# A change to a kernel

A Trainium2 kernel in Tile for eight cores. Each change is traced through the code before it is run; then its result is given, and at the end why.

## The inputs

From the reference program:

~~~python
kernel_name = 'mk_adj_preln_d1_adj_r2_568cc6'
_drawn_inputs = setup_float32
def setup_float32(seed: int=0):
    np.random.seed(seed)
    _w = jnp.asarray
    def _rec_inputs():
        import jax
        import jax.numpy as jnp
        _gk = jax.random.key(0)
        x = 7.22e-05 + 1 * jax.random.normal(jax.random.fold_in(_gk, 1), (4096, 256), jnp.float32)
        _a = jax.random.bernoulli(jax.random.fold_in(_gk, 2), 0.000488281, (4096, 4096))
        _a = jnp.logical_or(_a, jnp.eye(4096, dtype=bool))
        _af = _a.astype(jnp.float32)
        _af = _af * jax.random.uniform(jax.random.fold_in(_gk, 3), (4096, 4096), jnp.float32, 0.05, 1)
        adj = _af
        return (x, adj)
    x, adj = _rec_inputs()
    def _L0_gnn_setup():
        import jax, jax.numpy as jnp
        import numpy as np
        N = 8192
        F_IN = 256
        F_OUT = 256
        key = jax.random.key(0)
        k = jax.random.split(key, 6)
        h = jax.random.normal(k[0], (N, F_IN), dtype=jnp.float32)
        adj = jax.random.uniform(k[1], (N, N), dtype=jnp.float32)
        W_neigh = jax.random.normal(k[2], (F_OUT, F_IN), dtype=jnp.float32) * (1.0 / np.sqrt(F_IN))
        b_neigh = jax.random.normal(k[3], (F_OUT,), dtype=jnp.float32) * 0.01
        W_self = jax.random.normal(k[4], (F_OUT, F_IN), dtype=jnp.float32) * (1.0 / np.sqrt(F_IN))
        b_self = jax.random.normal(k[5], (F_OUT,), dtype=jnp.float32) * 0.01
        return {'h': h, 'adj': adj, 'W_neigh': W_neigh, 'b_neigh': b_neigh, 'W_self': W_self, 'b_self': b_self}
    _L0_gnn_all = _L0_gnn_setup()
    _L0_gnn_in = {k: v for k, v in _L0_gnn_all.items() if k in ('W_neigh', 'b_neigh', 'W_self', 'b_self')}
    del _L0_gnn_all
    return {'x': x, 'adj': adj, 'L0_gnn_W_neigh': _L0_gnn_in['W_neigh'], 'L0_gnn_b_neigh': _L0_gnn_in['b_neigh'], 'L0_gnn_W_self': _L0_gnn_in['W_self'], 'L0_gnn_b_self': _L0_gnn_in['b_self']}
def setup_float32(seed=0):
    import zlib
    import numpy as np
    out = dict(_drawn_inputs(seed))
    spreads = {}
    factors = {'L0_gnn_b_neigh': 8.0, 'L0_gnn_b_self': 8.0}
    for name, (base, spread) in spreads.items():
        noise = np.random.default_rng([zlib.crc32(name.encode()), seed]).standard_normal(out[name].shape)
        drawn = base * np.exp(spread * noise) if base else spread * noise
        out[name] = jnp.asarray(drawn.astype(out[name].dtype))
    for name, factor in factors.items():
        out[name] = (out[name] * factor).astype(out[name].dtype)
    return out
def setup_inputs():
    return {k: jnp.asarray(v).astype(jnp.bfloat16) for k, v in setup_float32(0).items()}
~~~

## The kernel

This version passes the check below.

~~~python
import concourse.bass as bass
import concourse.tile as tile
from concourse import mybir
from concourse.libnrt import PhysicalAddress, get_dma_mask_from_physical, logical_to_physical_core_id
from concourse.masks import make_identity
BF = mybir.dt.bfloat16
F32 = mybir.dt.float32
I32 = mybir.dt.int32
ALU = mybir.AluOpType
ACTF = mybir.ActivationFunctionType
ENG = mybir.EngineType
NR = 8
ND = 4
F = 256
RPC = 512
NB = RPC // 128
GW = 258
PW = 258
SYNC = mybir.DependencyInfo(mybir.DependencyClass.Sync, mybir.DependencyReason.DATA)
def input_shard_spec():
    return {"x": (("core_a", "core_b", "hbm"), None), "adj": (None, "core_a")}
def phys_of(arm, rank):
    base = arm.logical - arm.logical % NR
    return logical_to_physical_core_id(base + rank, arm.node_id_4 & 1, trn_type="TRN2")
def kernel(tc, ins, outs):
    nc = tc.nc
    x, adj = ins["x"], ins["adj"]
    wn, bn = ins["L0_gnn_W_neigh"], ins["L0_gnn_b_neigh"]
    ws, bs = ins["L0_gnn_W_self"], ins["L0_gnn_b_self"]
    out = outs[0]
    with (
        tc.sbuf_pool(name="const", bufs=1) as cp,
        tc.sbuf_pool(name="work", bufs=2) as wp,
        tc.psum_pool(name="pacc", bufs=4) as pacc,
        tc.psum_pool(name="pt", bufs=2) as ptp,
        tc.psum_pool(name="pm", bufs=2) as pmp,
        tc.manual_schedule(engines={ENG.PE, ENG.Activation, ENG.DVE, ENG.Pool, ENG.SP}),
    ):
        xk = cp.tile([128, NB, F], BF, name="xk")
        xv = x.rearrange("(I m e) f -> I m (e f)", I=2, e=2)
        wnat = [cp.tile([128, 2, F], BF, name=f"wnat{w}") for w in range(2)]
        nc.sync.dma_start(out=xk[:, 0], in_=xv[0, :, 0:F])
        nc.scalar.dma_start(out=wnat[0][:], in_=wn.rearrange("(b p) f -> p b f", p=128))
        nc.sync.dma_start(out=xk[:, 1], in_=xv[0, :, F:2 * F])
        A = [[[cp.tile([128, 8, cols], BF, name=f"A{h}{I}{c}") for c in range(RPC // cols)] for I in range(2)]
             for h, cols in enumerate((RPC // 2, RPC))]
        for arm in tc.SwitchCoreId([ENG.SP]):
            rank = arm.logical % NR
            for h in range(2):
                for I in range(2):
                    row = (rank if h else (rank + ND) % NR) * RPC + 256 * I
                    for c, a in enumerate(A[h][I]):
                        cols = a.shape[2]
                        for p in range(ND):
                            col = p * RPC + c * cols
                            nc.sync.dma_start(out=a[32 * p:32 * p + 32], in_=adj[row:row + 256, col:col + cols].rearrange("(r g) k -> r g k", g=8))
        warm = cp.tile([128, 512], BF, name="warm")
        nc.vector.memset(warm[:], 0.0)
        idb = cp.tile([128, 128], BF, name="idb")
        make_identity(nc, idb[:])
        nc.gpsimd.dma_start(out=xk[:, 2:4].rearrange("p e f -> p (e f)"), in_=xv[1])
        b2 = cp.tile([128, 2, F], BF, name="b2")
        GO = cp.tile([128, NB, GW], BF, name="GO")
        nc.gpsimd.memset(GO[:, :, F:GW], 1.0)
        nc.gpsimd.dma_start(out=wnat[1][:], in_=ws.rearrange("(b p) f -> p b f", p=128))
        nc.gpsimd.dma_start(out=b2[:, 0], in_=bn.rearrange("(o f) -> o f", o=1).broadcast_to([128, F]))
        nc.gpsimd.dma_start(out=b2[:, 1], in_=bs.rearrange("(o f) -> o f", o=1).broadcast_to([128, F]))
        PS = [cp.tile([128, PW], BF, name=f"PS{j}") for j in range(NB)]
        deg = cp.tile([128, NB], F32, name="deg")
        tiny = cp.tile([128, 1], F32, name="tiny")
        epst = cp.tile([128, 1], F32, name="epst")
        nc.vector.memset(epst[:], 1e-5)
        nc.scalar.activation(tiny[:], epst[:], ACTF.Sqrt)
        pwarm = pacc.tile([128, 512], F32, name="pwarm", tag="acc")
        def keep_warm(n, cols=512):
            for _ in range(n):
                nc.tensor.matmul(pwarm[:, 0:cols], lhsT=warm[:, 0:128], rhs=warm[:, 0:cols], start=True, stop=True)
        keep_warm(5)
        stats = cp.tile([128, NB, 6], F32, name="stats")
        mv = cp.tile([128, NB, 2], F32, name="mv")
        rstd = cp.tile([128, NB], F32, name="rstd")
        h = cp.tile([128, NB, F], BF, name="h")
        def stat(i):
            nc.vector.bn_stats(out=stats[:, i], in_=xk[:, i])
        def aggregate(i):
            nc.vector.bn_aggr(out=mv[:, i], in_=stats[:, i])
        def center(i):
            nc.vector.tensor_scalar(out=h[:, i], in0=xk[:, i], scalar1=mv[:, i, 0:1], scalar2=0.0, op0=ALU.subtract, op1=ALU.max)
        def deviation(i):
            nc.scalar.activation(rstd[:, i:i + 1], mv[:, i, 1:2], ACTF.Sqrt, bias=epst[:], scale=1.0)
        def reciprocal_std(i):
            nc.vector.reciprocal(rstd[:, i:i + 1], rstd[:, i:i + 1])
        wT = [cp.tile([128, 2, F], BF, name=f"wT{w}") for w in range(2)]
        def w_transpose(w):
            for fh in range(2):
                pw = pacc.tile([128, F], BF, name="pw", tag="acc")
                for ob in range(2):
                    nc.tensor.transpose(pw[:, ob * 128:(ob + 1) * 128], wnat[w][:, ob, fh * 128:(fh + 1) * 128], idb[:])
                nc.scalar.copy(wT[w][:, fh], pw[:])
        hT = cp.tile([128, 2, NB, 128], BF, name="hT")
        def h_transpose(i, evac=nc.scalar.copy):
            ph = ptp.tile([128, 2, 128], BF, name="ph", tag="t")
            for fh in range(2):
                nc.tensor.transpose(ph[:, fh], h[:, i, fh * 128:(fh + 1) * 128], idb[:])
            evac(hT[:, :, i], ph[:])
        def project(i, w, dst, pool=pmp, tag="m"):
            pg = pool.tile([128, F], F32, name="pg", tag=tag)
            for fh in range(2):
                nc.tensor.matmul(pg[:], lhsT=hT[:, fh, i], rhs=wT[w][:, fh], start=(fh == 0), stop=(fh == 1))
            nc.scalar.activation(dst, pg[:], ACTF.Copy, scale=rstd[:, i:i + 1])
        GM = [cp.tile([128, 4, GW], BF, name=f"GM{i}") for i in range(NB)]
        PT = [cp.tile([128, PW], BF, name=f"PT{j}") for j in range(NB)]
        OB = [[cp.tile([128, NR // n, F], BF, name=f"OB{j}{D}") for D in range(n)] for j, n in enumerate((1, 1, 1, 2))]
        with tc.collective(replica_groups=[list(range(NR))], shared_outs=[o[:] for o in GM + PT + sum(OB, [])], sems=NB + 2 + NB + 1 + 1) as cc:
            arrived_g, arrived_pt = cc.sems[0:NB], cc.sems[NB:NB + 2]
            arrived_ob = [cc.sems[6:7], cc.sems[7:8], cc.sems[8:9], cc.sems[9:11]]
            sent = cc.sems[11]
            def send_g(i):
                for arm in tc.SwitchCoreId([ENG.Pool]):
                    rank = arm.logical % NR
                    P = rank % ND
                    there = [PhysicalAddress.from_phys(phys_of(arm, rank - P + q)) for q in range(ND)]
                    def piece(u):
                        return ([GO[32 * u:32 * u + 32, i]],
                                [bass.Dst(GM[i][32 * P:32 * P + 32, u], rid=pa.rid, pnc=pa.pnc, write_sem=arrived_g[i].sem) for pa in there])
                    cc.remote_dma_fused([bass.RemoteDMATransfer(dma_engine_mask=0xFFFF, pieces=[piece(u) for u in range(4)])], local_sem=sent)
            AT = [[cp.tile([128, 8, 128], I32, name=f"AT{h}{i}") for i in range(NB)] for h in range(2)]
            def transpose_adj(h, i, I):
                parts = A[h][i // 2]
                src = parts[I if len(parts) == 2 else 0][:].bitcast(I32).rearrange("p (g e) (w c) -> p e w g c", e=2, c=32)[:, i % 2]
                if len(parts) == 1:
                    src = src[:, 4 * I:4 * I + 4]
                nc.vector.transpose(AT[h][i][:, 4 * I:4 * I + 4].rearrange("p w (r g) -> p w g r", g=4), src)
            selft = cp.tile([128, NB, F], F32, name="selft")
            def project_self(i):
                project(i, 1, selft[:, i], *((pmp, "m") if i >= 2 else (pacc, "acc")))
            stat(0)
            aggregate(0)
            deviation(0)
            center(0)
            w_transpose(0)
            stat(1)
            aggregate(1)
            h_transpose(0, nc.vector.tensor_copy)
            keep_warm(3, 128)
            reciprocal_std(0)
            center(1)
            deviation(1)
            project(0, 0, GO[:, 0, 0:F])
            send_g(0)
            stat(2)
            aggregate(2)
            h_transpose(1, nc.vector.tensor_copy)
            w_transpose(1)
            center(2)
            reciprocal_std(1)
            project(1, 0, GO[:, 1, 0:F])
            send_g(1)
            deviation(2)
            stat(3)
            h_transpose(2, nc.vector.tensor_copy)
            aggregate(3)
            center(3)
            reciprocal_std(2)
            project_self(0)
            project(2, 0, GO[:, 2, 0:F])
            send_g(2)
            transpose_adj(0, 0, 0)
            h_transpose(3)
            deviation(3)
            project_self(1)
            project_self(2)
            transpose_adj(0, 1, 0)
            reciprocal_std(3)
            for j, I in ((0, 1), (1, 1), (2, 0), (3, 0), (2, 1), (3, 1)):
                transpose_adj(0, j, I)
            for i in range(NB):
                cc.wait_inc(arrived_g[i], 64, acquire=[GM[i][:]])
            def mm(acc, h, j, i, first, last, cols=(0, GW - 1)):
                for u in range(4):
                    lw = AT[h][j][:, 4 * (i // 2) + u].bitcast(BF).rearrange("p (r e) -> p r e", e=2)[:, :, i % 2]
                    nc.tensor.matmul(acc[:], lhsT=lw, rhs=GM[i][:, u, cols[0]:cols[1]], start=(first and u == 0), stop=(last and u == 3))
            def send_partial(j):
                for arm in tc.SwitchCoreId([ENG.Pool]):
                    rank = arm.logical % NR
                    p1 = phys_of(arm, rank ^ ND)
                    pa = PhysicalAddress.from_phys(p1)
                    cc.remote_dma(PT[j][:], PS[j][:], remote_sem=arrived_pt[j // 2], pid=pa.pnc, routing_id=pa.rid, dma_engine_mask=get_dma_mask_from_physical(arm.pa.phys, p1), local_sem=sent)
            def partial(j, acc):
                nc.scalar.copy(PS[j][:, 0:F], acc[:, 0:F])
                d, hi, lo = deg[:, j:j + 1], PS[j][:, F:F + 1], PS[j][:, F + 1:F + 2]
                nc.scalar.activation(d, acc[:, F:F + 1], ACTF.Identity, bias=epst[:], scale=1.0)
                nc.scalar.copy(hi, d)
                nc.scalar.activation(lo, hi, ACTF.Identity, bias=d, scale=-1.0)
                send_partial(j)
            acc = [pacc.tile([128, GW - 1], F32, name="acc", tag="acc") for _ in range(2)]
            for i in range(NB):
                for j in range(2):
                    mm(acc[j], 0, j, i, i == 0, i == NB - 1)
                    if i == 0 and j == 0:
                        project(3, 0, GO[:, 3, 0:F])
                        send_g(3)
                        bsum = cp.tile([128, F], F32, name="bsum")
                        xb = cp.tile([128, NB, F], F32, name="xb")
                        nc.gpsimd.tensor_tensor(out=bsum[:], in0=b2[:, 0], in1=b2[:, 1], op=ALU.add)
                        for b in range(NB):
                            nc.gpsimd.tensor_tensor(out=xb[:, b], in0=xk[:, b], in1=bsum[:], op=ALU.add)
                if i == 1:
                    project_self(3)
            partial(0, acc[0])
            partial(1, acc[1])
            acc = [pacc.tile([128, GW - 1], F32, name="acc", tag="acc") for _ in range(2)]
            for I in range(2):
                for j in range(2):
                    for i in (2 * I, 2 * I + 1):
                        mm(acc[j], 0, j + 2, i, i == 0, i == NB - 1)
                    if I == 1:
                        partial(j + 2, acc[j])
            for i in range(NB):
                nc.vector.tensor_tensor(out=selft[:, i], in0=selft[:, i], in1=xb[:, i], op=ALU.add)
            outv = out.rearrange("(r I m e) f -> I e m r f", r=NR, I=2, e=2)
            def divide(j, sums, recip, cols):
                t = wp.tile([128, F], BF, name="t")
                n = cols[1] - cols[0]
                c = slice(*cols)
                nc.vector.scalar_tensor_tensor(out=t[:, 0:n], in0=sums, scalar=recip, in1=selft[:, j, c], op0=ALU.mult, op1=ALU.add)
                nc.vector.tensor_tensor(out=OB[j][0][:, 0, c], in0=t[:, 0:n], in1=xk[:, j, c], op=ALU.max)
            def finish(j, a):
                rd = wp.tile([128, 1], F32, name="rd")
                num = wp.tile([128, F], F32, name="num")
                nc.vector.tensor_tensor(out=rd[:], in0=a[:, F:F + 1], in1=pdeg[:, j:j + 1], op=ALU.add)
                nc.vector.tensor_tensor(out=num[:], in0=a[:, 0:F], in1=PT[j][:, 0:F], op=ALU.add)
                nc.vector.reciprocal(rd[:], rd[:])
                divide(j, num[:], rd[:], (0, F))
                deliver(j)
            def deliver(j, last=False):
                n = len(OB[j])
                for arm in tc.SwitchCoreId([ENG.Pool, ENG.SP]):
                    rank = arm.logical % NR
                    p0 = phys_of(arm, 0)
                    if rank == 0:
                        for D in range(n):
                            group = range(NR // n * D, NR // n * (D + 1))
                            got = sum(get_dma_mask_from_physical(phys_of(arm, r), p0).bit_count() for r in group if r)
                            cc.wait_inc(arrived_ob[j][D], got, acquire=[OB[j][D][:]])
                            nc.sync.dma_start(out=outv[j // 2, j % 2, :, group.start:group.stop], in_=OB[j][D][:])
                    else:
                        pa = PhysicalAddress.from_phys(p0)
                        D, slot = divmod(rank, NR // n)
                        cc.remote_dma(OB[j][D][:, slot], OB[j][0][:, 0], remote_sem=arrived_ob[j][D], pid=pa.pnc, routing_id=pa.rid,
                                      dma_engine_mask=get_dma_mask_from_physical(arm.pa.phys, p0), local_sem=sent)
                    if last:
                        total = NB * 16 + NB * 8 + (NB * get_dma_mask_from_physical(arm.pa.phys, p0).bit_count() if rank else 0)
                        cc.wait_inc(sent, total, acquire_for_writing=[GO[:]] + [p[:] for p in PS] + [o[:] for o in sum(OB, [])], block_collective=True)
            for h in range(2):
                cc.wait_inc(arrived_pt[h], 16, acquire=[PT[2 * h][:], PT[2 * h + 1][:]])
            pdeg = cp.tile([128, NB], F32, name="pdeg")
            own = [pacc.tile([128, GW - 1], F32, name="acc", tag="acc") for j in range(NB)]
            for j, I in ((0, 0), (0, 1), (1, 0), (1, 1)):
                transpose_adj(1, j, I)
            for j in range(NB - 1):
                nc.gpsimd.tensor_tensor(out=pdeg[:, j:j + 1], in0=PT[j][:, F:F + 1], in1=PT[j][:, F + 1:F + 2], op=ALU.add)
            for j in range(NB - 1):
                for i in range(NB):
                    mm(own[j], 1, j, i, i == 0, i == NB - 1)
                finish(j, own[j])
                if j < 2:
                    for I in range(2):
                        transpose_adj(1, j + 2, I)
            j = NB - 1
            low, high = own[j], pmp.tile([128, F // 2 + 1], F32, name="high", tag="m")
            cut = F // 2
            nc.tensor.matmul(high[:], lhsT=idb[:], rhs=PT[j][:, cut:F + 1], start=True, stop=False)
            nc.tensor.matmul(high[:, F - cut:], lhsT=idb[:], rhs=PT[j][:, F + 1:F + 2], start=False, stop=False)
            for i in range(NB):
                mm(high, 1, j, i, False, i == NB - 1, (cut, F + 1))
            nc.tensor.matmul(low[:, 0:cut], lhsT=idb[:], rhs=PT[j][:, 0:cut], start=True, stop=False)
            for i in range(NB):
                mm(low[:, 0:cut], 1, j, i, False, i == NB - 1, (0, cut))
            rd = wp.tile([128, 1], F32, name="rd")
            nc.vector.reciprocal(rd[:], high[:, F - cut:])
            divide(j, high[:, 0:F - cut], rd[:], (cut, F))
            divide(j, low[:, 0:cut], rd[:], (0, cut))
            deliver(j, last=True)
~~~

## The check

Each version is built for the chip and then run in the instruction-level simulator with its race detector on. The run must end, and the outputs must be finite and agree with the reference within bounds. A version can fail by a data race, a semaphore race, a deadlock, NaN or inf, wrong values, a read of memory that it has not written, or a refusal by the build. The simulator fills memory that was never written with NaN and refuses most reads of bytes that still belong to an earlier tile. Tile gives a tile its slot at its first write; tiles of one tag take their slots in the order in which the code first writes them, while other ready work may be reordered; a deadlock over slots is found when the kernel is built.

## Change 1, to the kernel above

~~~diff
--- before.py
+++ after.py
@@ -225,14 +225,26 @@
                 c = slice(*cols)
                 nc.vector.scalar_tensor_tensor(out=t[:, 0:n], in0=sums, scalar=recip, in1=selft[:, j, c], op0=ALU.mult, op1=ALU.add)
                 nc.vector.tensor_tensor(out=OB[j][0][:, 0, c], in0=t[:, 0:n], in1=xk[:, j, c], op=ALU.max)
-            def finish(j, a):
+            def gather_sums(j, a):
                 rd = wp.tile([128, 1], F32, name="rd")
                 num = wp.tile([128, F], F32, name="num")
                 nc.vector.tensor_tensor(out=rd[:], in0=a[:, F:F + 1], in1=pdeg[:, j:j + 1], op=ALU.add)
                 nc.vector.tensor_tensor(out=num[:], in0=a[:, 0:F], in1=PT[j][:, 0:F], op=ALU.add)
                 nc.vector.reciprocal(rd[:], rd[:])
+                return num, rd
+            def finish(j, a):
+                num, rd = gather_sums(j, a)
                 divide(j, num[:], rd[:], (0, F))
                 deliver(j)
+            def finish_aside(j, a):
+                num, rd = gather_sums(j, a)
+                nc.scalar.activation(num[:], num[:], ACTF.Copy, scale=rd[:])
+                nc.gpsimd.tensor_tensor(out=num[:], in0=num[:], in1=selft[:, j], op=ALU.add)
+                for b, I in ((2, 0), (2, 1)):
+                    transpose_adj(1, b, I)
+                nc.vector.tensor_tensor(out=OB[j][0][:, 0], in0=num[:], in1=xk[:, j], op=ALU.max)
+                deliver(j)
+                transpose_adj(1, 3, 0)
             def deliver(j, last=False):
                 n = len(OB[j])
                 for arm in tc.SwitchCoreId([ENG.Pool, ENG.SP]):
@@ -263,10 +275,12 @@
             for j in range(NB - 1):
                 for i in range(NB):
                     mm(own[j], 1, j, i, i == 0, i == NB - 1)
-                finish(j, own[j])
-                if j < 2:
-                    for I in range(2):
-                        transpose_adj(1, j + 2, I)
+                if j == 0:
+                    finish_aside(j, own[j])
+                else:
+                    finish(j, own[j])
+                if j == 1:
+                    transpose_adj(1, 3, 1)
             j = NB - 1
             low, high = own[j], pmp.tile([128, F // 2 + 1], F32, name="high", tag="m")
             cut = F // 2
~~~

### Trace

1. The diff, in order.
- `finish` is split. `gather_sums(j, a)` keeps the tiles `rd` and `num` (pool `wp`, bufs=2), the two DVE adds and the DVE reciprocal, and returns both tiles. `finish` calls it, then `divide` and `deliver`.
- `finish_aside(j, a)` is new: an ACT in-place scale of `num` by `rd`, a Pool in-place add of `selft[:, j]`, two DVE transposes into `AT[1][2]`, a DVE max into `OB[j][0][:, 0]`, `deliver(j)`, and a DVE transpose into `AT[1][3]`.
- The main loop calls `finish_aside` for j=0 and `finish` for j=1 and 2. After j=1 it issues `transpose_adj(1, 3, 1)`. The old loop over `j + 2` is gone.
- No new tile, PSUM tag or semaphore appears.

2. Is every adjacency transpose still made once, before its reader? The lines before the loop give (0,0), (0,1), (1,0), (1,1). Trip j=0 gives (2,0), (2,1), (3,0). Trip j=1 gives (3,1). Trip j=2 gives none. That makes eight of eight.
- Trip j=2 runs `mm(own[2], 1, 2, i, ...)`, which reads `AT[1][2][:, 4 * (i // 2) + u]`, words 0 to 7. Both halves were written in trip 0.
- The tail's `mm(high, 1, j, ...)` with j=3 reads `AT[1][3]`. Its words 0 to 3 come from trip 0 and its words 4 to 7 from trip 1.
- The source for b=2 and b=3 is `A[1][1]`, one part of 512 columns, so `src[:, 4 * I:4 * I + 4]` selects as before. All writes precede their reads in the code, so each read carries a dependency on them. Closed.

3. Are the names right inside the new functions? `j` and `a` are parameters, and `b` and `I` are local loop names. `transpose_adj` has its own `h`, so the outer `h` rebound by `for h in range(2)` does not matter. `pdeg` is assigned after the `def` but before the first call, as a variable of the enclosing kernel. Closed.

4. Operands of the ACT line: `nc.scalar.activation(num[:], num[:], ACTF.Copy, scale=rd[:])`. `num` is [128, 256] F32 in SBUF and `rd` is [128, 1] F32 in SBUF. `project` has the same form, `ACTF.Copy, scale=rstd[:, i:i + 1]`. The Trainium skill's ScalarE page states that scale may be a per-partition pointer operand and that copy belongs to every table set, so an active Sqrt set does not spoil it.
- Does the scale see a stale reciprocal? `nc.vector.reciprocal(rd[:], rd[:])` writes the same tile on DVE, and the read on ACT is a tracked cross-engine dependency. The same goes for the DVE add that writes `num`.
- Input and output have the same pattern, element for element, so the in-place form overwrites nothing that is still to be read. Closed.

5. Operands of the Pool line: `nc.gpsimd.tensor_tensor(out=num[:], in0=num[:], in1=selft[:, j], op=ALU.add)`. GpSimd cannot touch PSUM, so placement is the question. `num` comes from `wp` and `selft` from `cp`, both SBUF. The only PSUM operand, `a`, is read in `gather_sums` by DVE. Shapes are [128, 256] three times, all F32.
- Who wrote `selft[:, 0]`? `project_self(0)` on ACT, then the DVE loop `selft[:, i] + xb[:, i]`, printed before the call. No later instruction writes `selft`. The Pool read is ordered behind that DVE write.
- Pool neighbours: before it come the three `pdeg` adds, which do not write `num` or `selft`; after it comes `deliver(0)`. Stale reads across Q7 cores need another core's partitions, and here each core reads its own sixteen. Closed.

6. The DVE queue in trip 0 is now: rd add, num add, reciprocal, T(2,0), T(2,1), max, T(3,0). The max reads `num` after Pool's in-place write: `nc.vector.tensor_tensor(out=OB[j][0][:, 0], in0=num[:], in1=xk[:, j], op=ALU.max)`. Is there a wait circle? DVE waits for Pool, Pool waits for ACT, ACT waits for the reciprocal, which is earlier on DVE. The two transposes wait only for loads of `A[1][1]`, issued at the start on SP. Pool reaches its add before `deliver(0)`, so the blocking wait inside `deliver` cannot sit in front of it. No circle.

7. Across cores: rank 0 in `deliver(0)` waits on `arrived_ob[0][0]` for `got`. The other ranks send after their own max, which needs their own `own[0]`, `PT[0]`, `selft` and Pool add. Rank 0's contributions to them, `send_g` and `send_partial`, were issued on Pool before. Blocking rank 0's Pool here holds back no input of another core's `deliver(0)`. Trips 1 and 2 use Pool only within `deliver`, in the same order on all cores. Closed.

8. Slots in `wp`. `num` is first written in trips 0, 1 and 2: slots 0, 1, 0. Trip 2 must wait until num(0) is released, whose last reader is the DVE max, earlier on DVE. `rd` is written in trips 0, 1, 2 and in the tail: slots 0, 1, 0, 1. rd(0)'s last reader is now the ACT scale; the trip 2 add on DVE waits for it, and DVE has already passed a max that depends on it. `t` is no longer taken in trip 0: trips 1 and 2 and the two tail calls give slots 0, 1, 0, 1. Each earlier holder's reader lies earlier on DVE. No deadlock over slots.

9. PSUM. `own[0]` is read only by the two adds in `gather_sums`, as before. PE accumulates `own[1]` next, in another tile of `acc` with its own bank. `high` in `pmp` is untouched.

10. Values. The old path rounds `sums*recip + selft` to the BF tile `t` and then takes the max with `xk`. The new path keeps F32 through scale and add, and rounds once at `OB`. The formula is the same: the reciprocal of the summed degree times the summed rows, plus self, then max. Mixed F32 and BF inputs on DVE already occur in `in0=a[:, 0:F], in1=PT[j][:, 0:F]`. The difference is at most a BF rounding.

11. Semaphore totals. `deliver` is still called once for each j: 0 inside `finish_aside`, 1 and 2 inside `finish`, 3 in the tail. `NB * 16 + NB * 8 + NB * bit_count` still counts four of each send. `OB[0][0][:, 0]` is fully written, all 256 columns, before the remote send or rank 0's store, which are tracked on that tile.

12. Weighing. Nothing found leads to a failure. The riskiest new access is Pool's in-place write of `num` between an ACT write and a DVE read. It is closed by `in0=num[:]` in both consumers, which name the same tile, and by the Pool add standing before `deliver(j)`. The forecast is a pass.

Verdict before the run: it passes the check (chance of passing: 93 in 100).

### Result

The version passed the check.

## Why change 1 passed

A near version was refused by the build:

~~~text
AssertionError: tensor_tensor on nc.gpsimd: max with in0 dt.float32, in1 dt.bfloat16 and out dt.bfloat16 has no Pool-engine datapath: with a floating-point out the Pool engine runs only pow, or add, subtract and mult on floating-point inputs (neuron-cc: NCC_IBIR766 "the Pool engine only supports pow/add/subtract/mult for float TensorTensor", or NCC_IXCG966 / NCC_IXCG083 when in0 is a 32- or 64-bit integer); use nc.vector.tensor_tensor
~~~

From that version to this one:

~~~diff
--- before.py
+++ after.py
@@ -241,6 +241,9 @@
                 nc.scalar.activation(num[:], num[:], ACTF.Copy, scale=rd[:])
                 nc.gpsimd.tensor_tensor(out=num[:], in0=num[:], in1=selft[:, j], op=ALU.add)
-                nc.gpsimd.tensor_tensor(out=OB[j][0][:, 0], in0=num[:], in1=xk[:, j], op=ALU.max)
+                for b, I in ((2, 0), (2, 1)):
+                    transpose_adj(1, b, I)
+                nc.vector.tensor_tensor(out=OB[j][0][:, 0], in0=num[:], in1=xk[:, j], op=ALU.max)
                 deliver(j)
+                transpose_adj(1, 3, 0)
             def deliver(j, last=False):
                 n = len(OB[j])
@@ -275,6 +278,4 @@
                 if j == 0:
                     finish_aside(j, own[j])
-                    for b, I in ((2, 0), (2, 1), (3, 0)):
-                        transpose_adj(1, b, I)
                 else:
                     finish(j, own[j])
~~~

The easiest place to break is the choice of engine for the three steps that replace `divide` at j=0. The line that keeps it right is `nc.vector.tensor_tensor(out=OB[j][0][:, 0], in0=num[:], in1=xk[:, j], op=ALU.max)`: the max runs on the Vector engine, and only the add stays on Pool.

The near version put that same max on `nc.gpsimd`, with `num` float32, `xk` bfloat16 and `OB` bfloat16. The build stopped with "has no Pool-engine datapath", and the message states the rule: with a floating-point output Pool runs only pow, or add, subtract and mult on floating-point inputs. The Pool line that remains, `nc.gpsimd.tensor_tensor(out=num[:], in0=num[:], in1=selft[:, j], op=ALU.add)`, is a float32 add on SBUF tiles and falls inside that rule.

The moved transposes stay complete: (2,0), (2,1) and (3,0) inside `finish_aside`, and (3,1) after j=1, all before `mm` reads `AT[1][2]` and `AT[1][3]`. The chain DVE, ACT, Pool, DVE on `num` goes through one tile, so each hand-over is a tracked dependency.

On a chip. No chip run of this version is shown, and a pass in the simulator leaves that open.

The trace in hindsight. The forecast was right. Steps 2, 5 and 6 carry it: eight transposes before their readers, SBUF operands on Pool, no circle of waits. Step 5 checked memory, shape and dtype but not whether Pool has the operation `add`; that open doubt is settled by the message, which lists add among the allowed operations. Step 7 says of rank 0 "Blocking rank 0's Pool here", which is false: in `deliver(0)` the `cc.wait_inc` for `arrived_ob` has no `block_collective=True`, executes nothing and holds no engine; only the later `nc.sync.dma_start` that reads `OB[j][D]` waits. The same applies to step 6, "the blocking wait inside `deliver`": at j=0 `last` is False, so no blocking wait is issued. Both conclusions stand without it.

To carry over. When an elementwise step is moved to the Pool engine, check the operation itself against what Pool can run for those dtypes, besides memory space and ordering: in this case a floating-point add builds and a max is refused.
